# A change to a kernel

A Trainium2 kernel in raw Bass. Each change is traced through the code before it is run; then its result is given, and at the end why.

## The inputs

From the reference program:

~~~python
kernel_name = 'mk_early_fusion_d1_tok_img768_r4_66c0dc'
~~~

The reference program's inputs, by name, type and shape:

~~~text
x: float32 [16, 3, 128, 128]
txt: float32 [16, 32, 192]
L0_tok_conv_w: float32 [192, 3, 16, 16]
L0_tok_conv_b: float32 [192]
L0_tok_wq: float32 [192, 192]
L0_tok_bq: float32 [192]
L0_tok_wk: float32 [192, 192]
L0_tok_bk: float32 [192]
L0_tok_wv: float32 [192, 192]
L0_tok_bv: float32 [192]
L0_tok_wo: float32 [192, 192]
L0_tok_bo: float32 [192]
L0_attn_W_in: float32 [192, 768]
L0_attn_conv_w: float32 [4, 1, 384]
L0_attn_conv_b: float32 [384]
L0_attn_W_x: float32 [384, 80]
L0_attn_W_dt: float32 [48, 384]
L0_attn_b_dt: float32 [384]
L0_attn_A_log: float32 [384, 16]
L0_attn_D_param: float32 [384]
L0_attn_W_out: float32 [384, 192]
L0_ffn_w_in: float32 [1024, 192]
L0_ffn_g_in: float32 [192]
L0_ffn_w_out: float32 [192, 512]
L0_ffn_g_out: float32 [512]
~~~

## The kernel

This version passes the check below. Parts that the changes do not touch are left out, as marked.

~~~python
from contextlib import ExitStack
import math
import concourse.bass as bass
from concourse import mybir
F32 = mybir.dt.float32
BF16 = mybir.dt.bfloat16
ALU = mybir.AluOpType
ACT = mybir.ActivationFunctionType
AX = mybir.AxisListType
NB, NP, NT = 16, 64, 32
L = NP + NT
D = 192
F = 96
# ... lines 14 to 16 left out
PAIRS = NB // 2
GP = 512
DI, CT = 384, 3
NS = 16
RANK = 48
HB = NB // 2
HT = HB * L
FH = 512
KW = 4
MAGIC = 12582912.0
SMALL_T = 2.0 ** -8
# ... lines 28 to 38 stand in the diff
           ("x", 2), ("dt", 2), ("x", 3), ("dt", 3))
B_COUNT = {"turn": 2, "in": 6, "x": 2, "dt": 3}
B_FIRST = {w: sum(B_COUNT[v[0]] for v in B_ORDER[:i]) for i, w in enumerate(B_ORDER)}
B_ALL = 4 * sum(B_COUNT.values())
# ... lines 43 to 52 stand in the diff
        sems = {}
        def sem(name):
            if name not in sems:
                sems[name] = ctx.enter_context(nc.semaphore(name))
            return sems[name]
        CST = sb("cst_sb", [128, 262])
        ident, half_ident, headmask = CST[:, 0:128], CST[:, 128:256], CST[0:F, 256:262]
        v128 = sb("v128", [128, 69])
        convw = v128[:, 0:12].rearrange("p (m k) -> p m k", k=KW)
        convb, bdt, dpar = v128[:, 12:15], v128[:, 15:18], v128[:, 18:21]
# ... lines 63 to 68 stand in the diff
        diagD = sb("diagD", [128, CT, 128])
        v96 = sb("v96", [F, 8])
        w_in_sb = sb("w_in_sb", [F, 2, 2 * DI])
        w_xd_sb = sb("w_xd_sb", [128, CT, RANK])
        w_xbc_sb = sb("w_xbc_sb", [128, CT, 2 * NS])
        w_dt_sb = sb("w_dt_sb", [RANK, DI])
        w_out_sb = sb("w_out_sb", [128, CT, D])
        f_in_q = sb("f_in_q", [F, 2, 2 * FH], BF16)
        f_out_q = sb("f_out_q", [128, 4, D], BF16)
        g_in_bc = sb("g_in_bc", [F, D])
        g_out_bc = sb("g_out_bc", [F, FH])
        bo_bc = sb("bo_bc", [NP, D])
        ones = sb("ones", [128, 128])
        wsum = sb("wsum", [128, 2])
# ... lines 83 to 89 stand in the diff
        def carve(n, lanes=128, at=None):
            if at is not None:
                used[0] = at
            a = used[0]
            used[0] += n
            assert used[0] <= BIG, used[0]
            return big[0:lanes, a:a + n]
# ... lines 97 to 103 stand in the diff
        later = [group(GROUP0 + 2 * GROUP), group(2 * GROUP)]
        du = [group(GROUP0 + 3 * GROUP), group(3 * GROUP)]
        sres = [group(GATES), group(GATES + GROUP)]
        qT = carve(2048, F, at=0).rearrange("p (h m t) -> p h m t", h=2, m=2)
        kT = carve(2048, F).rearrange("p (h m t) -> p h m t", h=2, m=2)
        kbd = carve(2 * 2 * HPT * 128, F).rearrange("p (s m j t) -> p s m j t", s=2, m=2, j=HPT)
        prob = carve(2 * 768).rearrange("p (s c) -> p s c", s=2)
        pT = carve(2 * 768).rearrange("p (s g q) -> p s g q", s=2, g=6)
        vbd = carve(NB * 6 * 34).rearrange("p (b g c) -> p b g c", b=NB, g=6)
        ao = carve(2 * D).rearrange("p (s c) -> p s c", s=2)
        aoT = carve(256, F).rearrange("p (m t) -> p m t", m=2)
        smax = carve(2 * HEADS).rearrange("p (s c) -> p s c", s=2)
        rden = carve(2 * HEADS).rearrange("p (s c) -> p s c", s=2)
        wA = carve(4 * 2 * D, F).rearrange("p (w m n) -> p w m n", w=4, m=2)
        wq_sb, wk_sb, wv_sb, wo_sb = (wA[:, i] for i in range(4))
        f_in_raw = carve(2048, F)
        f_out_raw = carve(768)
        tT = carve(2048, F, at=GATES).rearrange("p (h m t) -> p h m t", h=2, m=2)
        f_tmp = carve(2048)
        xs = [carve(KT * GP, at=GROUP0 + i * KT * GP).rearrange("p (k t) -> p k t", k=KT) for i in range(2)]
        cw_sb = carve(KT * D).rearrange("p (k n) -> p k n", k=KT)
        def b_scratch(at):
            xn = carve(QB * D, L, at=at).rearrange("p (b c) -> p b c", b=QB)
            xnT = carve(2 * QT, F).rearrange("p (m t) -> p m t", m=2)
            xd = carve(QT, RANK)
            return xn, xnT, xd
        B_SIZE = QB * D + 3 * QT
        B_AT = [b_scratch(GATES - B_SIZE * (q + 1)) for q in range(4)]
        PRE_AT = GATES - 4 * B_SIZE
        pres = [carve(CT * QT, at=PRE_AT - CT * QT * (q + 1)).rearrange("p (m t) -> p m t", m=CT) for q in range(2)]
        late = sb("late", [128, 2, (CT + 1) * QT])
        pres += [late[:, i, 0:CT * QT].rearrange("p (m t) -> p m t", m=CT) for i in range(2)]
        B_AT[2:] = [(*B_AT[a][0:2], late[0:RANK, i, CT * QT:(CT + 1) * QT]) for i, a in enumerate((2, 0))]
        def part(groups, q, m=slice(0, CT)):
            return groups[q // 2][:, m, QT * (q % 2):QT * (q % 2) + QT]
        bcs = sb("bcs", [2 * NS, QT])
        bst = sb("bst", [L, QB, 6])
# ... lines 141 to 149 stand in the diff
        st = carve(4 * 20 * QB, L).rearrange("p (s k b) -> p s k b", s=4, k=20)
        dst = carve(4 * QB * 6, L).rearrange("p (s b c) -> p s b c", s=4, b=QB)
        dmv = carve(4 * QB * 2, L).rearrange("p (s b c) -> p s b c", s=4, b=QB)
        qTb = carve(4 * QB * D // 2, F).bitcast(BF16).rearrange("p (s b m t) -> p s b m t", s=4, b=QB, m=2)
        sq = carve(2 * FH // 2, L, at=RINGS).bitcast(BF16).rearrange("p (s c) -> p s c", s=2)
        y2T = carve(2 * 4 * L // 2).bitcast(BF16).rearrange("p (s g t) -> p s g t", s=2, g=4)
        yq = carve(2 * FH, L).rearrange("p (s c) -> p s c", s=2)
# ... lines 157 to 173 stand in the diff
            return bank((4, 6)[b % 2])
        FFN_OUT_BANK = bank(7)
        LOADS = {"x1": 1, "cw": 1, "v": 3, "qkv": 3, "wo": 2, "txt": 1, "ffn": 2, "mix": 5, "g": 2}
        block = ctx.enter_context(nc.Block())
        @block.sync
        def _(sp):
            def load(name, dst, src):
                sp.dma_start(dst, src).then_inc(sem("ld_" + name), 16)
# ... lines 182 to 191 left out
            load("wo", bo_bc[:, :], bo.partition_broadcast(NP))
# ... lines 193 to 197 left out
            load("mix", w_xbc_sb[:, :, :], w_xbc)
            load("mix", w_dt_sb[:, :], w_dt)
# ... lines 200 to 218 stand in the diff
                             h[:, QB * q:QB * (q + 1), :]).then_inc(sem("out_stored"), 16)
# ... lines 220 to 229 stand in the diff
                ins.then_inc(sem("pool_chain"), 1)
                pool.wait_ge(sem("pool_chain"), chain[0])
            link(nc.gpsimd.memset(minus_half[:, :], -0.5))
            link(nc.gpsimd.memset(vbd, 0.0))
            link(nc.gpsimd.memset(vbd[0:64, :, :, HD:HD + 1], 1.0))
# ... lines 235 to 237 left out
            for p in range(PAIRS):
# ... lines 239 to 242 left out
                nc.gpsimd.tensor_tensor(
                    kbd[:, p % 2],
                    kT[:, hf, :, c:c + 128].unsqueeze(2).broadcast_to([F, 2, HPT, 128]),
                    headmask.unsqueeze(1).unsqueeze(3).broadcast_to([F, 2, HPT, 128]),
                    ALU.mult).then_inc(sem("kbd_ready"), 1)
# ... lines 248 to 252 left out
            def series(q):
                t = part(later, q)
                pool.wait_ge(sem("tt_ready"), q + 1)
                link(nc.gpsimd.tensor_scalar(part(du, q), t, -0.5, 1.0, ALU.mult, ALU.add))
                nc.gpsimd.tensor_tensor(part(du, q), part(du, q), t, ALU.mult).then_inc(sem("series_ready"), 1)
            def times_u(q):
# ... lines 259 to 291 stand in the diff
            def rstd_in(q):
                v = st[:, q, 2]
                pool.wait_ge(sem("var_ready"), q + 1)
                nc.gpsimd.tensor_tensor(v, v, minus_half[0:L, :], ALU.pow).then_inc(sem("rstd_ready"), 1)
            def gain_in(q):
                pool.wait_ge(sem("ld_g"), 16 * LOADS["g"])
                pool.wait_ge(sem("xn_scaled"), q + 1)
                X = xq[:, q % 2]
                nc.gpsimd.tensor_tensor(X, X, g_in_bc[:, :].unsqueeze(1).broadcast_to([L, QB, D]), ALU.mult
                                        ).then_inc(sem("xg_ready"), 1)
            def gain_out(b):
                pool.wait_ge(sem("sq_done"), b + 1)
                y = yf[:, (b // QB) % 2, b % QB, :]
                nc.gpsimd.tensor_tensor(y, y, g_out_bc[:, :], ALU.mult).then_inc(sem("yg_ready"), 1)
# ... lines 306 to 309 left out
            for q in range(4):
                rsqrt_norm()
# ... lines 312 to 335 stand in the diff
                gain_out(QB * q + 1)
                if q == 0:
# ... lines 338 to 346 left out
        def _(pe):
# ... lines 348 to 350 left out
            for hf in range(2):
                if hf:
                    pe.wait_ge(sem("ld_x1"), 16)
                for m in range(2):
                    for k in range(KT):
                        if hf == 0 and m == 0 and k % 2 == 0:
                            pe.wait_ge(sem("ld_x0_%d" % k), 16)
                        ins = mm(bank(2 * hf + m)[0:F, :], cw_sb[:, k, F * m:F * (m + 1)], xs[hf][:, k, :],
# ... lines 359 to 361 left out
            mm(bank(7)[:, 0:2], ones[:, :], wsum[:, :], True, True).then_inc(sem("wsum_ps"), 1)
            pe.wait_ge(sem("ld_qkv"), 16 * LOADS["qkv"])
            at = 4
            for hf in range(2):
                pe.wait_ge(sem("qkv_sb"), 2 * hf + 2)
                for w in (wq_sb, wk_sb):
                    for m in range(2):
                        if at == 7:
                            pe.wait_ge(sem("wmean_ready"), 1)
                        if at >= 8:
                            pe.wait_ge(sem("qkv_sb"), at - 7)
# ... lines 373 to 455 left out
            def in_proj(q):
# ... lines 457 to 459 left out
                pe.wait_ge(sem("b_left"), B_FIRST["turn", q] + 2)
                for j in range(2 * CT):
                    k = B_FIRST["in", q] + j
# ... lines 463 to 465 left out
                    for m in range(2):
                        ins = mm(b_bank(k)[:, 0:QT], w_in_sb[:, m, 128 * j:128 * j + 128], xnT[:, m, :],
                                 m == 0, m == 1)
                    ins.then_inc(sem("b_ps"), 1)
            def x_proj(q):
                pe.wait_ge(sem("u_ready"), q + 1)
                for k, w, n in ((B_FIRST["x", q], w_xd_sb, RANK), (B_FIRST["x", q] + 1, w_xbc_sb, 2 * NS)):
                    bank_free(k)
                    for m in range(CT):
                        ins = mm(b_bank(k)[0:n, 0:QT], w[:, m, :], part(u, q, m), m == 0, m == CT - 1)
                    ins.then_inc(sem("b_ps"), 1)
            def dt_proj(q):
                pe.wait_ge(sem("b_left"), B_FIRST["x", q] + 1)
                for m in range(CT):
                    k = B_FIRST["dt", q] + m
# ... lines 481 to 503 stand in the diff
                    pe.wait_ge(sem(held[front_of(j)][0]), held[front_of(j)][1])
# ... lines 505 to 511 stand in the diff
                        t = L * ((2 * j + b2) % HB)
                        for m in range(CT):
                            ins = mm(o_[0:L, D * b2:D * b2 + D], sres[q // 2][:, m, t:t + L], w_out_sb[:, m, :],
# ... lines 515 to 524 left out
                    ins.then_inc(sem("q1T_ps"), 1)
            def ffn_in(b):
# ... lines 527 to 533 stand in the diff
                for n in range(2):
                    for m in range(2):
                        ins = mm(bank(g + n)[0:L, :], qTb[:, q, b % QB, m, :],
# ... lines 537 to 575 left out
                    turn_xn(0)
                    in_proj(0)
# ... lines 578 to 603 stand in the diff
            ffn_in(2)
            ffn_in(3)
# ... lines 606 to 609 left out
            for q in range(1, 4):
                for b in range(QB * q + 2, min(QB * q + 6, NB)):
# ... lines 612 to 617 left out
        def _(act):
            chain = [0]
            def link(ins):
                chain[0] += 1
                ins.then_inc(sem("act_chain"), 1)
                act.wait_ge(sem("act_chain"), chain[0])
            act.dma_start(cw_sb, cw).then_inc(sem("ld_cw"), 16)
            act.wait_ge(sem("ld_v"), 16 * LOADS["v"])
            av = Aneg[:, :, :].rearrange("p n m -> p (n m)")
            act.wait_ge(sem("alog_ready"), 1)
            nc.scalar.activation(av, av, ACT.Exp).then_inc(sem("expA"), 1)
            at = 0
            def evac(dst, bias):
                nonlocal at
                act.wait_ge(sem("qkv_ps"), at + 1)
                nc.scalar.activation(dst, bank(at % 8)[0:F, :], ACT.Identity, bias=bias).then_inc(sem("qkv_sb"), 1)
# ... lines 634 to 643 left out
            for hf in range(2):
                for s in range(2):
                    act.wait_ge(sem("qkv_ps"), at + 1)
# ... lines 647 to 653 left out
                    at += 1
            def turned(q):
                for m in range(2):
                    k = B_FIRST["turn", q] + m
                    act.wait_ge(sem("b_ps"), k + 1)
                    nc.scalar.activation(B_AT[q][1][:, m, :], b_bank(k)[0:F, 0:QT], ACT.Copy).then_inc(sem("b_left"), 1)
            def in_proj(q):
                for j in range(CT):
                    k = B_FIRST["in", q] + j
                    act.wait_ge(sem("b_ps"), k + 1)
                    nc.scalar.activation(part(du, q, j), b_bank(k)[:, 0:QT], ACT.Copy)
                    nc.scalar.activation(part(u, q, j), b_bank(k)[:, 0:QT], ACT.Identity, bias=convb[:, j:j + 1],
                                         scale=convw[:, j, KW - 1:KW]).then_inc(sem("b_left"), 1)
                for j in range(CT):
                    k = B_FIRST["in", q] + CT + j
                    act.wait_ge(sem("b_ps"), k + 1)
                    nc.scalar.activation(part(sres, q, j), b_bank(k)[:, 0:QT], ACT.Silu).then_inc(sem("b_left"), 1)
            def silu_u(q):
                act.wait_ge(sem("conv_done"), q + 1)
                nc.scalar.activation(part(u, q), part(u, q), ACT.Silu).then_inc(sem("u_ready"), 1)
            def x_proj(q):
                xd = B_AT[q][2]
                act.wait_ge(sem("b_ps"), B_FIRST["x", q] + 1)
                nc.scalar.activation(xd, b_bank(B_FIRST["x", q])[0:RANK, 0:QT], ACT.Copy).then_inc(sem("b_left"), 1)
                act.wait_ge(sem("b_ps"), B_FIRST["x", q] + 2)
                if q:
                    act.wait_ge(sem("bc_stored"), 32 * q)
# ... lines 681 to 687 stand in the diff
                    k = B_FIRST["dt", q] + m
                    act.wait_ge(sem("b_ps"), k + 1)
                    nc.scalar.activation(pres[q][:, m, :], b_bank(k)[:, 0:QT], ACT.Identity, bias=bdt[:, m:m + 1])
                    nc.scalar.activation(part(later, q, m), b_bank(k)[:, 0:QT], ACT.Abs, bias=bdt[:, m:m + 1]
                                         ).then_inc(sem("b_left"), 1)
                act.wait_ge(sem("b_left"), B_FIRST["dt", q] + 3)
            def logs(q):
# ... lines 695 to 713 stand in the diff
                    act.wait_ge(sem("sq_done"), b - 1)
                nc.scalar.activation(sq[:, b % 2], yf[:, (b // QB) % 2, b % QB, :], ACT.Square,
                                     accum_out=st[:, b // QB, 9, b % QB:b % QB + 1]).then_inc(sem("sq_done"), 1)
            def scale_in(q):
                act.wait_ge(sem("shift_ready"), q + 1)
                for b in range(QB):
                    ins = nc.scalar.activation(xq[:, q % 2, b, :], h[:, QB * q + b, :], ACT.Identity,
                                               bias=st[:, q, 1, b:b + 1], scale=st[:, q, 2, b:b + 1])
                ins.then_inc(sem("xn_scaled"), 1)
            def quant_in(q):
                act.wait_ge(sem("q1_scale"), q + 1)
                for b in range(QB):
                    X = xq[:, q % 2, b, :]
                    ins = nc.scalar.activation(X, X, ACT.Identity, bias=magic[0:L, 0:1], scale=st[:, q, 6, b:b + 1])
                    if b % 2:
                        ins.then_inc(sem("q1_ready"), 1)
            def q1_out(q):
                for j in (2 * q, 2 * q + 1):
                    act.wait_ge(sem("q1T_ps"), j + 1)
                    nc.scalar.activation(
                        qTb[:, q, 2 * (j % 2):2 * (j % 2) + 2].rearrange("p b m t -> p (b m t)"),
                        front_bank(j)[0:F, 0:4 * L], ACT.Identity, bias=magic[0:F, 1:2]).then_inc(sem("q1T_sb"), 1)
            def silu_gate(b):
# ... lines 737 to 739 left out
                nc.scalar.activation(sg[:, b % 2, :], bank(gate_banks(b) + 1)[0:L, :], ACT.Silu,
                                     scale=st[:, b // QB, 8, b % QB:b % QB + 1]).then_inc(sem("sg_ready"), 1)
            def q2_out(b):
# ... lines 743 to 745 left out
                nc.scalar.activation(y2T[:, b % 2].rearrange("p g t -> p (g t)"), q2T_bank(b)[:, 0:4 * L], ACT.Identity,
                                     bias=magic[:, 1:2]).then_inc(sem("q2T_sb"), 1)
# ... lines 748 to 750 left out
            for i in range(PAIRS + 4):
# ... lines 752 to 757 left out
                if 0 <= p < PAIRS:
# ... lines 759 to 761 left out
                    nc.scalar.activation(pT[:, p % 2].rearrange("p g q -> p (g q)"), bank(2, 2)[:, 0:768], ACT.Copy
                                         ).then_inc(sem("pT_sb"), 1)
                p = i - 3
                if 0 <= p < PAIRS:
# ... lines 766 to 768 left out
                    for m in range(2):
                        ins = nc.scalar.activation(aoT[:, m, :], bank(5)[0:F, 128 * m:128 * m + 128], ACT.Identity,
                                                   bias=v96[:, 6 + m:7 + m])
# ... lines 772 to 778 left out
            for q in range(3):
# ... lines 780 to 787 left out
                    dt_proj(q)
                    logs(q)
# ... lines 790 to 816 stand in the diff
                if q == 0:
                    silu_gate(0)
# ... lines 819 to 839 left out
                    quant_in(2)
                    q1_out(2)
# ... lines 842 to 852 stand in the diff
                ins.then_inc(sem("dve_chain"), 1)
                dve.wait_ge(sem("dve_chain"), chain[0])
# ... lines 855 to 860 left out
            V.memset(ones[:, :], 1.0)
            V.memset(guard[:, :], HALF_LN_GUARD)
            V.memset(magic[:, 0:1], MAGIC)
            V.memset(magic[:, 1:2], -MAGIC)
            link(V.memset(keep[:, :], 1.0))
            link(V.memset(keep[:, :].rearrange("p (b l) -> p b l", b=QB)[:, :, L - 1:L], 0.0))
# ... lines 867 to 873 stand in the diff
            V.tensor_reduce(wsum[0:F, 0:1], f_in_raw, AX.X, ALU.add, apply_absolute_value=True)
            V.tensor_reduce(wsum[:, 1:2], f_out_raw, AX.X, ALU.add, apply_absolute_value=True
                            ).then_inc(sem("wsum_ready"), 1)
# ... lines 877 to 882 stand in the diff
                            ).then_inc(sem("wmean_ready"), 1)
            dve.wait_ge(sem("wmean_ready"), 1)
            link(V.reciprocal(wscale[:, :], wmean[:, :]))
            for raw, n, lanes, i, quantized in ((f_in_raw, 2048, F, 0, f_in_q[:, :, :]), (f_out_raw, 768, 128, 1, f_out_q[:, :, :])):
                tmp = f_tmp[0:lanes, 0:n]
                link(V.tensor_scalar(tmp, raw, wscale[0:lanes, i:i + 1], MAGIC, ALU.mult, ALU.add))
                link(V.tensor_scalar(tmp, tmp, MAGIC, -1.0, ALU.subtract, ALU.max))
                link(V.tensor_scalar(quantized.rearrange("p m n -> p (m n)"), tmp, 1.0, None, ALU.min))
            dve.wait_ge(sem("ld_wo"), 16 * LOADS["wo"])
            def softmax_in(p):
                sc = bank(0, 2)[:, :].rearrange("p (m c) -> p m c", m=2)[:, :, 0:HPT * NP].rearrange(
# ... lines 894 to 896 left out
                link(V.tensor_reduce(mx, sc, AX.X, ALU.max))
                if p >= 2:
                    dve.wait_ge(sem("pT_ps"), p - 1)
                V.tensor_tensor(prob[:, p % 2].rearrange("p (m j t) -> p m j t", m=2, j=HPT), sc,
                                mx.unsqueeze(3).broadcast_to([128, 2, HPT, NP]), ALU.subtract
                                ).then_inc(sem("s_read"), 1)
            def softmax_out(p):
                ov = bank(4)[:, 0:HEADS * 17].rearrange("p (h c) -> p h c", c=17)
                dve.wait_ge(sem("o_ps"), p + 1)
                link(V.reciprocal(rden[:, p % 2, :], ov[:, :, HD]))
# ... lines 907 to 911 left out
            def add_bo(p):
                dve.wait_ge(sem("wo_ps"), p + 1)
                V.tensor_tensor(h[0:NP, 2 * p:2 * p + 2, :], bank(6)[0:NP, 0:2 * D].rearrange("p (b c) -> p b c", b=2),
                                bo_bc[:, :].unsqueeze(1).broadcast_to([NP, 2, D]), ALU.add).then_inc(sem("h_sb"), 1)
            def norm(q):
# ... lines 917 to 928 left out
                for b in range(QB):
                    ins = V.tensor_scalar(xn[:, b, :], h[:, QB * q + b, :], rstd[:, b:b + 1], nmr[:, b:b + 1],
                                          ALU.mult, ALU.add)
                ins.then_inc(sem("xn_ready"), 1)
            def conv(q):
                for j in range(CT):
                    dve.wait_ge(sem("b_left"), B_FIRST["in", q] + 1 + j)
                    xi = part(du, q, j).rearrange("p (b l) -> p b l", b=QB)
                    xv = part(u, q, j).rearrange("p (b l) -> p b l", b=QB)
                    for s in range(1, KW):
                        ins = V.scalar_tensor_tensor(xv[:, :, s:L], xi[:, :, 0:L - s], convw[:, j, KW - 1 - s:KW - s],
                                                     xv[:, :, s:L], ALU.mult, ALU.add)
                        if s < KW - 1:
                            link(ins)
                ins.then_inc(sem("conv_done"), 1)
            def softplus(q):
                dl = part(delta, q)
                dve.wait_ge(sem("lg_ready"), q + 1)
                for m in range(CT):
                    ins = V.scalar_tensor_tensor(part(delta, q, m), part(later, q, m), SMALL_T, part(delta, q, m),
                                                 ALU.is_ge, ALU.mult)
                link(ins)
                dve.wait_ge(sem("series_ready"), q + 1)
                link(V.tensor_tensor(dl, part(du, q), dl, ALU.max))
                for m in range(CT):
                    V.scalar_tensor_tensor(part(delta, q, m), pres[q][:, m, :], 0.0, part(delta, q, m), ALU.max, ALU.add
                                           ).then_inc(sem("delta_ready"), 1)
                for m in range(CT):
# ... lines 957 to 996 stand in the diff
                for j in range(2):
                    b = QB * q + 2 * j
                    dve.wait_ge(sem("op_ps"), 2 * q + j + 1)
                    V.tensor_tensor(h[:, b:b + 2, :], front_bank(2 * q + j)[0:L, 0:2 * D].rearrange(
                        "p (b c) -> p b c", b=2), h[:, b:b + 2, :], ALU.add).then_inc(sem("h_mid"), 1)
# ... lines 1002 to 1004 left out
                link(ins)
                for b in range(QB):
                    ins = V.bn_aggr(dmv[:, q, b, :], dst[:, q, b, :])
                link(ins)
                V.tensor_scalar(S[:, 2], dmv[:, q, :, 1], 1.0 + RMS_EPS, RMS_EPS * LN_EPS, ALU.mult, ALU.add
                                ).then_inc(sem("var_ready"), 1)
            def shift_in(q):
                S = st[:, q]
                dve.wait_ge(sem("rstd_ready"), q + 1)
                V.scalar_tensor_tensor(S[:, 1], dmv[:, q, :, 0], -1.0, S[:, 2], ALU.mult, ALU.mult
                                       ).then_inc(sem("shift_ready"), 1)
            def max_in(q):
                S = st[:, q]
                dve.wait_ge(sem("xg_ready"), q + 1)
                link(V.tensor_reduce(S[:, 3], xq[:, q % 2], AX.X, ALU.max, apply_absolute_value=True))
                link(V.tensor_scalar(S[:, 4], S[:, 3], Q_EPS, None, ALU.max))
                link(V.reciprocal(S[:, 5], S[:, 4]))
                V.tensor_scalar(S[:, 8], S[:, 4], wmean[0:L, 0:1], 1.0 / 127.0, ALU.mult, ALU.mult)
                V.tensor_scalar(S[:, 6], S[:, 5], 127.0, None, ALU.mult).then_inc(sem("q1_scale"), 1)
# ... lines 1024 to 1027 left out
            def mean_square(q):
# ... lines 1029 to 1032 left out
                V.tensor_scalar(S[:, 11], S[:, 11], 1.0 / FH, RMS_EPS, ALU.mult, ALU.add).then_inc(sem("msq_ready"), 1)
# ... lines 1034 to 1049 left out
            def quant_out(b):
# ... lines 1051 to 1054 left out
                V.tensor_scalar(yq[:, b % 2, :], yf[:, q % 2, b % QB, :], st[:, q, 15, b % QB:b % QB + 1], MAGIC,
                                ALU.mult, ALU.add).then_inc(sem("q2_ready"), 1)
            def finish(b):
                dve.wait_ge(sem("f2_ps"), b + 1)
                V.scalar_tensor_tensor(h[:, b, :], FFN_OUT_BANK[0:L, 0:D], st[:, b // QB, 16, b % QB:b % QB + 1],
                                       h[:, b, :], ALU.mult, ALU.add).then_inc(sem("h_final"), 1)
# ... lines 1061 to 1073 left out
            conv(1)
            conv(2)
            softplus(0)
# ... lines 1077 to 1104 stand in the diff
                times_up(b + 1)
                if q == 0:
# ... lines 1107 to 1199 left out
~~~

## The check

Each version is built for the chip and then run in the instruction-level simulator with its race detector on. The run must end, and the outputs must be finite and agree with the reference within bounds. A version can fail by a data race, a semaphore race, a deadlock, NaN or inf, wrong values, a read of memory that it has not written, or a refusal by the build. The simulator fills memory that was never written with NaN and refuses most reads of bytes that still belong to an earlier tile.

## Change 1, to the kernel above

~~~diff
--- before.py
+++ after.py
@@ -28,11 +28,14 @@
 LN_EPS, RMS_EPS, Q_EPS = 1e-5, 1e-6, 1e-5
 HALF_LN_GUARD = 0.5 * 12.0 * math.log(10.0)
 A_LOG_TOP = 80.0
-UNITS = 2 * CT
-TURNS = NS // 2
-POOL_C = (False, True, True, False, False, False)
 QB = 4
 QT = QB * L
+NQ = NB // QB
+STEPS = NQ * NS
+RING = 4
+PAIR = 2
+A_LOG_LOW = -80.0
+EDGE_DECAY = 256.0
 B_ORDER = (("turn", 0), ("in", 0), ("turn", 1), ("in", 1),
            ("turn", 2), ("x", 0), ("in", 2), ("dt", 0),
            ("turn", 3), ("x", 1), ("dt", 1), ("in", 3),
@@ -43,10 +46,11 @@
 SCORES0_AT = 2
 NORM_STEPS, IN0_STEP, CONV0_STEP = (7, 9), 8, 11
 GROUP = CT * HT
-BIG = 10 * GROUP + 3 * UNITS * HT
+STEP = CT * QT
+BIG = 10 * GROUP + 3 * RING * STEP
 def early_fusion(nc, x_cols, txt, cw, vec96, wq, wk, wv, wo, bo, vec128, w_in, w_xd, w_xbc, w_dt, w_out,
                  f_in, f_out, g_in, g_out, cst, out):
-    bc_dram = nc.dram_tensor("bc_rows", (2, NS, 2, HT), F32).ap()
+    bc_dram = nc.dram_tensor("bc_rows", (NQ, NS, 2, QT), F32).ap()
     with ExitStack() as ctx:
         def sb(name, shape, dt=F32):
             return ctx.enter_context(nc.sbuf_tensor(name, shape, dt))
@@ -63,6 +67,7 @@
         alog = v128[:, 21:69]
         Aneg = sb("Aneg", [128, NS, CT])
         Ahalf = sb("Ahalf", [128, NS, CT])
+        edge = sb("edge", [128, CT])
         guard = sb("guard", [128, 1])
         magic = sb("magic", [128, 2])
         minus_half = sb("minus_half", [128, QB])
@@ -83,7 +88,7 @@
         wmean = sb("wmean", [128, 2])
         wscale = sb("wscale", [128, 2])
         h = sb("h", [L, NB, D])
-        bc = sb("bc", [128, 2, 2, HT])
+        bc = sb("bc", [128, RING, 2, QT])
         keep = sb("keep", [128, QT])
         big = sb("big", [128, BIG])
         used = [0]
@@ -97,7 +102,7 @@
         def group(at):
             return carve(GROUP, at=at).rearrange("p (m t) -> p m t", m=CT)
         RINGS = 4 * GROUP
-        GATES = RINGS + 3 * UNITS * HT
+        GATES = RINGS + 3 * RING * STEP
         GROUP0 = GATES + 2 * GROUP
         u = [group(GROUP0), group(0)]
         delta = [group(GROUP0 + GROUP), group(GROUP)]
@@ -141,9 +146,8 @@
         bmv = sb("bmv", [L, QB, 2])
         rstd = sb("rstd", [L, QB])
         nmr = sb("nmr", [L, QB])
-        aR = carve(UNITS * HT, at=RINGS).rearrange("p (s b l) -> p s b l", s=UNITS, b=HB)
-        gR = carve(UNITS * HT).rearrange("p (s b l) -> p s b l", s=UNITS, b=HB)
-        vR = carve(UNITS * HT).rearrange("p (s t) -> p s t", s=UNITS)
+        gR = carve(RING * STEP, at=RINGS + RING * STEP).rearrange("p (s m t) -> p s m t", s=RING, m=CT)
+        vR = carve(RING * STEP).rearrange("p (s m t) -> p s m t", s=RING, m=CT)
         xq = carve(2 * QB * D, L, at=GROUP0).rearrange("p (s b c) -> p s b c", s=2, b=QB)
         sg = carve(2 * FH, L).rearrange("p (s c) -> p s c", s=2)
         yf = carve(2 * QB * FH, L).rearrange("p (s b c) -> p s b c", s=2, b=QB)
@@ -157,17 +161,22 @@
         PS = ctx.enter_context(nc.psum_tensor("PS", [128, 8 * 512], F32))
         def bank(i, n=1):
             return PS[:, 512 * i:512 * (i + n)]
-        Y_PIECES = (((0, 512), (512, 768)), ((768, 1024), (1024, 1536)), ((1536, 2048), (2048, 2304)))
+        def y_of(m):
+            return bank(m)[:, 0:QT]
+        y_all = bank(0, CT).rearrange("p (m t) -> p m t", m=CT)[:, :, 0:QT]
+        def state_of(m):
+            return bank(CT + m)[:, 0:QT]
+        pair_states = bank(CT, PAIR).rearrange("p (m t) -> p m t", m=PAIR)[:, :, 0:QT]
         def b_bank(k):
             return bank(b_bank_of(k))
         def b_bank_of(k):
             if k < B_FIRST["turn", 1]:
                 return (7, 0, 1)[k % 3]
-            return k % 8 if k < B_FIRST["x", 2] else 5 + k % 3
+            return k % 8 if k < B_FIRST["x", 2] else 6 + k % 2
         def gate_banks(b):
             return 2 * (b % 2)
         def front_of(j):
-            return 5 + j % 2 if j < HB // 2 else 5
+            return 6 + j % 2 if j < HB - 2 else 5
         def front_bank(j):
             return bank(front_of(j))
         def q2T_bank(b):
@@ -200,19 +209,14 @@
             load("mix", w_out_sb[:, :, :], w_out)
             load("g", g_in_bc[:, :], g_in.partition_broadcast(F))
             load("g", g_out_bc[:, :], g_out.partition_broadcast(F))
-            for hf in range(2):
-                sp.wait_ge(sem("bc_stored"), 64 * (hf + 1))
-                with sp.Fori(0, TURNS) as i:
-                    free = i + hf * TURNS + 1
-                    for s in range(2):
-                        sp.wait_ge(sem("v_ready%d" % (CT * s + CT - 1)), free)
-                        sp.dma_start(bc[:, s, 0, :], bc_dram[hf, i * 2 + s, 0].partition_broadcast(128)
-                                     ).then_inc(sem("b_here%d" % s), 16)
-                    for s in range(2):
-                        for r in range(CT * s, CT * s + CT):
-                            sp.wait_ge(sem("c_done%d" % r), free)
-                        sp.dma_start(bc[:, s, 1, :], bc_dram[hf, i * 2 + s, 1].partition_broadcast(128)
-                                     ).then_inc(sem("c_here%d" % s), 16)
+            for g in range(STEPS):
+                if g % NS == 0:
+                    sp.wait_ge(sem("bc_stored"), 32 * (g // NS + 1))
+                if g >= RING:
+                    sp.wait_ge(sem("pair_c_done"), g - RING + 1)
+                    sp.wait_ge(sem("last_c_done"), g - RING + 1)
+                sp.dma_start(bc[:, g % RING], bc_dram[g // NS, g % NS].partition_broadcast(128)
+                             ).then_inc(sem("bc_here%d" % (g % RING)), 16)
             for q in range(NB // QB):
                 sp.wait_ge(sem("h_final"), QB * (q + 1))
                 sp.dma_start(out[QB * q:QB * (q + 1)].rearrange("b l d -> l b d"),
@@ -220,10 +224,6 @@
             sp.wait_ge(sem("out_stored"), 16 * (NB // QB))
         @block.gpsimd
         def _(pool):
-            for r in range(UNITS):
-                pool.sem_inc(sem("v_ready%d" % r), 1)
-                if POOL_C[r]:
-                    pool.sem_inc(sem("c_done%d" % r), 1)
             chain = [0]
             def link(ins):
                 chain[0] += 1
@@ -259,33 +259,31 @@
                 pool.wait_ge(sem("delta_ready"), CT * (q + 1))
                 nc.gpsimd.tensor_tensor(part(du, q), part(delta, q), part(u, q), ALU.mult).then_inc(sem("du_ready"), 1)
                 pool.wait_ge(sem("du_ready"), q + 1)
-            def turns(hf, first, last):
-                with pool.Fori(first, last) as i:
-                    free = i + hf * TURNS + 1
-                    here = free + 1
-                    def du_b(r):
-                        s, m = r // CT, r % CT
-                        if m == 0:
-                            pool.wait_ge(sem("b_here%d" % s), free * 16)
-                        pool.wait_ge(sem("y_acc%d" % r), free)
-                        nc.gpsimd.tensor_tensor(vR[:, r, :], du[hf][:, m, :], bc[:, s, 0, :],
-                                                ALU.mult).then_inc(sem("v_ready%d" % r), 1)
-                    def times_c(r):
-                        s = r // CT
-                        pool.wait_ge(sem("c_here%d" % s), free * 16)
-                        pool.wait_ge(sem("hg_done%d" % r), here)
-                        nc.gpsimd.tensor_tensor(vR[:, r, :], vR[:, r, :], bc[:, s, 1, :],
-                                                ALU.mult).then_inc(sem("c_done%d" % r), 1)
-                    lead = 4
-                    for r in range(UNITS + lead):
-                        if r < UNITS:
-                            du_b(r)
-                        if r >= lead and POOL_C[r - lead]:
-                            times_c(r - lead)
-                pool.wait_ge(sem("v_ready%d" % (UNITS - 1)), hf * TURNS + last + 1)
-                for r in range(UNITS):
-                    if POOL_C[r]:
-                        pool.wait_ge(sem("c_done%d" % r), hf * TURNS + last + 1)
+            def edges(q):
+                pool.wait_ge(sem("later_ready"), CT * (q + 1))
+                pool.wait_ge(sem("edge_ready"), 1)
+                d = part(delta, q).rearrange("p m (b l) -> p m b l", b=QB)[:, :, :, 0]
+                nc.gpsimd.tensor_tensor(d, ones[:, 0:CT * QB].rearrange("p (m b) -> p m b", m=CT),
+                                        edge[:, :].unsqueeze(2).broadcast_to([128, CT, QB]), ALU.mult
+                                        ).then_inc(sem("edges_in"), 1)
+            def times_b(g):
+                q, r = g // NS, g % RING
+                pool.wait_ge(sem("bc_here%d" % r), 16 * (g // RING + 1))
+                if g >= RING:
+                    pool.wait_ge(sem("y_acc"), g - RING + 1)
+                nc.gpsimd.tensor_tensor(vR[:, r], part(du, q), bc[:, r, 0:1, :].broadcast_to([128, CT, QT]),
+                                        ALU.mult).then_inc(sem("v_ready"), 1)
+            def times_c(g):
+                r = g % RING
+                pool.wait_ge(sem("pair_done"), g + 1)
+                nc.gpsimd.tensor_tensor(vR[:, r, 0:PAIR], vR[:, r, 0:PAIR],
+                                        bc[:, r, 1:2, :].broadcast_to([128, PAIR, QT]), ALU.mult
+                                        ).then_inc(sem("pair_c_done"), 1)
+            def steps(first, last):
+                for g in range(first, last):
+                    if g + 2 < STEPS:
+                        times_b(g + 2)
+                    times_c(g)
             def rsqrt_norm():
                 rsqrt(rstd[:, :])
                 pool.wait_ge(sem("rs_out"), turns_rs[0])
@@ -312,24 +310,32 @@
             for q in range(2):
                 series(q)
                 times_u(q)
+            edges(0)
+            edges(1)
             pool.wait_ge(sem("edges_set"), 1)
             pool.wait_ge(sem("b_left"), B_FIRST["x", 2])
-            turns(0, 0, 4)
+            times_b(0)
+            times_b(1)
+            steps(0, 16)
             series(2)
-            turns(0, 4, 5)
+            steps(16, 20)
             times_u(2)
-            turns(0, 5, 7)
+            steps(20, 22)
+            edges(2)
+            steps(22, 28)
             series(3)
-            turns(0, 7, TURNS)
+            steps(28, 32)
             times_u(3)
-            turns(1, 0, 3)
+            steps(32, 34)
+            edges(3)
+            steps(34, 44)
             rstd_in(0)
-            turns(1, 3, 4)
+            steps(44, 48)
             gain_in(0)
             rstd_in(1)
-            turns(1, 4, 5)
+            steps(48, 52)
             gain_in(1)
-            turns(1, 5, TURNS)
+            steps(52, STEPS)
             rstd_in(2)
             for q in range(4):
                 gain_out(QB * q)
@@ -481,23 +487,24 @@
                     bank_free(k)
                     mm(b_bank(k)[:, 0:QT], w_dt_sb[:, 128 * m:128 * m + 128], B_AT[q][2], True, True
                        ).then_inc(sem("b_ps"), 1)
-            def start_y(hf):
-                if hf:
-                    pe.wait_ge(sem("yg_done"), CT)
+            def start_y(q):
+                if q:
+                    pe.wait_ge(sem("yg_done"), q)
                 for m in range(CT):
-                    for c0, c1 in Y_PIECES[m]:
-                        pe.matmul(PS[:, c0:c1], diagD[:, m, :], u[hf][:, m, c0 - HT * m:c1 - HT * m],
-                                  start=(c0 != HT), stop=False, skip_group_check=True)
-            def turns(hf, first, last):
-                with pe.Fori(first, last) as i:
-                    here = i + hf * TURNS + 2
-                    for r in range(UNITS):
-                        m = r % CT
-                        pe.wait_ge(sem("c_done%d" % r), here)
-                        for c0, c1 in Y_PIECES[m]:
-                            ins = pe.matmul(PS[:, c0:c1], half_ident, vR[:, r, c0 - HT * m:c1 - HT * m],
-                                            start=False, stop=True, skip_group_check=True)
-                        ins.then_inc(sem("y_acc%d" % r), 1)
+                    pe.matmul(y_of(m), diagD[:, m, :], part(u, q, m), start=True, stop=False, skip_group_check=True)
+            def steps(first, last):
+                for g in range(first, last):
+                    r = g % RING
+                    if g % NS == 0:
+                        start_y(g // NS)
+                    for m in range(CT):
+                        if m == 0:
+                            pe.wait_ge(sem("pair_c_done"), g + 1)
+                        if m == PAIR:
+                            pe.wait_ge(sem("last_c_done"), g + 1)
+                        ins = pe.matmul(y_of(m), half_ident, vR[:, r, m], start=False, stop=True,
+                                        skip_group_check=True)
+                    ins.then_inc(sem("y_acc"), 1)
             held = {}
             def front(j, reader):
                 if front_of(j) in held:
@@ -505,7 +512,7 @@
                 held[front_of(j)] = (reader, j + 1)
                 return front_bank(j)
             def out_proj(q):
-                pe.wait_ge(sem("yg_done"), CT * (q // 2) + CT)
+                pe.wait_ge(sem("yg_done"), q + 1)
                 for j in (2 * q, 2 * q + 1):
                     o_ = front(j, "h_mid")
                     for b2 in range(2):
@@ -527,7 +534,7 @@
                 q = b // QB
                 pe.wait_ge(sem("q1T_sb"), b // 2 + 1)
                 if b == 0:
-                    pe.wait_ge(sem("yg_done"), 2 * CT)
+                    pe.wait_ge(sem("yg_done"), NQ)
                 if b >= 2:
                     pe.wait_ge(sem("yf_ready"), b - 1)
                 g = gate_banks(b)
@@ -578,26 +585,22 @@
             for what, q in B_ORDER[2:B_ORDER.index(("dt", 2))]:
                 {"turn": turn_xn, "in": in_proj, "x": x_proj, "dt": dt_proj}[what](q)
             pe.wait_ge(sem("b_left"), B_FIRST["x", 2])
-            for r in range(UNITS):
-                pe.sem_inc(sem("y_acc%d" % r), 1)
-            start_y(0)
+            steps(0, 2)
             dt_proj(2)
-            turns(0, 0, 3)
+            steps(2, 12)
             x_proj(3)
-            turns(0, 3, 5)
+            steps(12, 20)
             dt_proj(3)
-            turns(0, 5, TURNS)
-            start_y(1)
+            steps(20, 36)
             pe.wait_ge(sem("b_left"), B_ALL)
-            turns(1, 0, 1)
             out_proj(0)
-            turns(1, 1, 2)
+            steps(36, 40)
             out_proj(1)
-            turns(1, 2, 6)
+            steps(40, 54)
             turn_q1(0)
-            turns(1, 6, 7)
+            steps(54, 60)
             turn_q1(1)
-            turns(1, 7, TURNS)
+            steps(60, STEPS)
             ffn_in(0)
             ffn_in(1)
             out_proj(2)
@@ -681,7 +684,7 @@
                 nc.scalar.activation(bcs[:, :], b_bank(B_FIRST["x", q] + 1)[0:2 * NS, 0:QT], ACT.Copy).then_inc(sem("b_left"), 1)
                 act.wait_ge(sem("b_left"), B_FIRST["x", q] + 2)
                 for s in range(2):
-                    act.dma_start(bc_dram[q // 2, :, s, QT * (q % 2):QT * (q % 2) + QT],
+                    act.dma_start(bc_dram[q, :, s, :],
                                   bcs[NS * s:NS * (s + 1), :]).then_inc(sem("bc_stored"), 16)
             def dt_proj(q):
                 for m in range(CT):
@@ -695,19 +698,31 @@
                 nc.scalar.activation(part(later, q), part(later, q), ACT.Exp, scale=-1.0).then_inc(sem("tt_ready"), 1)
                 act.wait_ge(sem("tt_ready"), q + 1)
                 nc.scalar.activation(part(delta, q), part(later, q), ACT.Ln, bias=1.0).then_inc(sem("lg_ready"), 1)
-            def turns(hf, first, last):
-                with act.Fori(first, last) as i:
-                    free = i + hf * TURNS + 1
-                    for r in range(UNITS):
-                        s, m = r // CT, r % CT
-                        dl = delta[hf][:, m, :].rearrange("p (b l) -> p b l", b=HB)
-                        lt = later[hf][:, m, :].rearrange("p (b l) -> p b l", b=HB)
-                        act.wait_ge(sem("scan_done%d" % r), free)
-                        nc.scalar.activation(aR[:, r, :, 1:L], dl[:, :, 1:L], ACT.Exp,
-                                             scale=Aneg[:, i * 2 + s, m:m + 1]).then_inc(sem("a_ready%d" % r), 1)
-                        act.wait_ge(sem("hg_done%d" % r), free)
-                        nc.scalar.activation(gR[:, r, :, 0:L - 1], lt[:, :, 1:L], ACT.Tanh, bias=guard[:, :],
-                                             scale=Ahalf[:, i * 2 + s, m:m + 1]).then_inc(sem("g_ready%d" % r), 1)
+            def steps(first, last):
+                for g in range(first, last):
+                    q, n, r = g // NS, g % NS, g % RING
+                    if n == 0:
+                        act.wait_ge(sem("edges_in"), q + 1)
+                        act.wait_ge(sem("later_ready"), CT * (q + 1))
+                    def decay(m):
+                        nc.scalar.activation(state_of(m), part(delta, q, m), ACT.Exp, scale=Aneg[:, n, m:m + 1]
+                                             ).then_inc(sem("a_ready%d" % m), 1)
+                    def guards(m):
+                        lt = part(later, q, m).rearrange("p (b l) -> p b l", b=QB)
+                        return nc.scalar.activation(
+                            gR[:, r, m].rearrange("p (b l) -> p b l", b=QB)[:, :, 0:L - 1], lt[:, :, 1:L], ACT.Tanh,
+                            bias=guard[:, :], scale=Ahalf[:, n, m:m + 1])
+                    if g:
+                        act.wait_ge(sem("pair_done"), g)
+                    for m in range(PAIR):
+                        decay(m)
+                    for m in range(PAIR):
+                        ins = guards(m)
+                    ins.then_inc(sem("g_pair"), 1)
+                    guards(PAIR).then_inc(sem("g_last"), 1)
+                    if g:
+                        act.wait_ge(sem("last_c_done"), g)
+                    decay(PAIR)
             def square(b):
                 act.wait_ge(sem("yf_ready"), b + 1)
                 if b >= 2:
@@ -790,27 +805,25 @@
                 if q == 1:
                     in_proj(3)
             act.wait_ge(sem("edges_set"), 1)
-            turns(0, 0, 3)
+            steps(0, 12)
             silu_u(3)
             dt_proj(2)
             logs(2)
-            turns(0, 3, 5)
+            steps(12, 20)
             x_proj(3)
-            turns(0, 5, 6)
+            steps(20, 24)
             dt_proj(3)
             logs(3)
-            turns(0, 6, TURNS)
-            act.wait_ge(sem("later_ready"), 4 * CT)
-            turns(1, 0, 4)
+            steps(24, 48)
             scale_in(0)
-            turns(1, 4, 5)
+            steps(48, 52)
             scale_in(1)
-            turns(1, 5, 6)
+            steps(52, 56)
             quant_in(0)
-            turns(1, 6, 7)
+            steps(56, 60)
             q1_out(0)
             quant_in(1)
-            turns(1, 7, TURNS)
+            steps(60, STEPS)
             q1_out(1)
             for q in range(4):
                 b = QB * q
@@ -842,11 +855,6 @@
             outs(3)
         @block.vector
         def _(dve):
-            for r in range(UNITS):
-                dve.sem_inc(sem("scan_done%d" % r), 1)
-                dve.sem_inc(sem("hg_done%d" % r), 1)
-                if not POOL_C[r]:
-                    dve.sem_inc(sem("c_done%d" % r), 1)
             chain = [0]
             def link(ins):
                 chain[0] += 1
@@ -867,7 +875,7 @@
             link(V.memset(wsum[:, :], 0.0))
             dve.wait_ge(sem("ld_v"), 16 * LOADS["v"])
             av = Aneg[:, :, :].rearrange("p n m -> p (n m)")
-            V.tensor_scalar(av, alog, A_LOG_TOP, None, ALU.min).then_inc(sem("alog_ready"), 1)
+            V.tensor_scalar(av, alog, A_LOG_TOP, A_LOG_LOW, ALU.min, ALU.max).then_inc(sem("alog_ready"), 1)
             for m in range(CT):
                 V.tensor_scalar(diagD[:, m, :], ident, dpar[:, m:m + 1], None, ALU.mult)
             dve.wait_ge(sem("ld_ffn"), 16 * LOADS["ffn"])
@@ -877,6 +885,9 @@
             dve.wait_ge(sem("expA"), 1)
             link(V.tensor_scalar(av, av, -1.0, None, ALU.mult))
             V.tensor_scalar(Ahalf[:, :, :].rearrange("p n m -> p (n m)"), av, 0.5, None, ALU.mult)
+            link(V.tensor_reduce(edge[:, :], Aneg[:, :, :].rearrange("p n m -> p m n"), AX.X, ALU.max))
+            link(V.reciprocal(edge[:, :], edge[:, :]))
+            V.tensor_scalar(edge[:, :], edge[:, :], -EDGE_DECAY, None, ALU.mult).then_inc(sem("edge_ready"), 1)
             dve.wait_ge(sem("wsum_ps"), 1)
             V.tensor_scalar(wmean[:, 0:1], bank(7)[:, 0:1], 1.0 / (2 * FH * D), Q_EPS, ALU.mult, ALU.max)
             V.tensor_scalar(wmean[:, 1:2], bank(7)[:, 1:2], 1.0 / (FH * D), Q_EPS, ALU.mult, ALU.max
@@ -957,40 +968,44 @@
                     dve.wait_ge(sem("delta_ready"), CT * q + m + 1)
                     V.tensor_tensor_scan(part(later, q, m)[:, ::-1], keep[:, ::-1], part(delta, q, m)[:, ::-1],
                                          0.0, ALU.mult, ALU.add).then_inc(sem("later_ready"), 1)
-            def turns(hf, first, last):
-                with dve.Fori(first, last) as i:
-                    free = i + hf * TURNS + 1
-                    here = free + 1
-                    def scan(r):
-                        v = vR[:, r, :]
-                        dve.wait_ge(sem("a_ready%d" % r), free)
-                        dve.wait_ge(sem("v_ready%d" % r), here)
-                        V.tensor_tensor_scan(v, aR[:, r].rearrange("p b l -> p (b l)"), v, 0.0, ALU.mult, ALU.add
-                                             ).then_inc(sem("scan_done%d" % r), 1)
-                    def guarded(r):
-                        v = vR[:, r, :]
-                        dve.wait_ge(sem("g_ready%d" % r), free)
-                        dve.wait_ge(sem("scan_done%d" % r), here)
-                        V.scalar_tensor_tensor(v, gR[:, r].rearrange("p b l -> p (b l)"), 1.0, v, ALU.add, ALU.mult
-                                               ).then_inc(sem("hg_done%d" % r), 1)
-                    def times_c(r):
-                        s, v = r // CT, vR[:, r, :]
-                        dve.wait_ge(sem("c_here%d" % s), free * 16)
-                        dve.wait_ge(sem("hg_done%d" % r), here)
-                        V.tensor_tensor(v, v, bc[:, s, 1, :], ALU.mult).then_inc(sem("c_done%d" % r), 1)
-                    for r in range(UNITS + 2):
-                        if r < UNITS:
-                            scan(r)
-                        if 0 <= r - 1 < UNITS:
-                            guarded(r - 1)
-                        if 0 <= r - 2 < UNITS and not POOL_C[r - 2]:
-                            times_c(r - 2)
-            def gate(hf):
-                for m in range(CT):
-                    dve.wait_ge(sem("y_acc%d" % (CT + m)), TURNS * (hf + 1) + 1)
-                for m in range(CT):
-                    V.tensor_tensor(sres[hf][:, m, :], PS[:, HT * m:HT * (m + 1)], sres[hf][:, m, :], ALU.mult
-                                    ).then_inc(sem("yg_done"), 1)
+            def scan(g, m):
+                h_ = state_of(m)
+                dve.wait_ge(sem("a_ready%d" % m), g + 1)
+                dve.wait_ge(sem("v_ready"), g + 1)
+                V.tensor_tensor_scan(h_, h_, vR[:, g % RING, m, :], 0.0, ALU.mult, ALU.add
+                                     ).then_inc(sem("scan_done%d" % m), 1)
+            def guard_pair(g):
+                r = g % RING
+                dve.wait_ge(sem("g_pair"), g + 1)
+                for m in range(PAIR):
+                    dve.wait_ge(sem("scan_done%d" % m), g + 1)
+                V.scalar_tensor_tensor(vR[:, r, 0:PAIR], gR[:, r, 0:PAIR], 1.0, pair_states, ALU.add, ALU.mult
+                                       ).then_inc(sem("pair_done"), 1)
+            def guard_last(g):
+                h_ = state_of(PAIR)
+                dve.wait_ge(sem("g_last"), g + 1)
+                dve.wait_ge(sem("scan_done%d" % PAIR), g + 1)
+                V.scalar_tensor_tensor(h_, gR[:, g % RING, PAIR], 1.0, h_, ALU.add, ALU.mult
+                                       ).then_inc(sem("last_done"), 1)
+            def times_c(g):
+                r = g % RING
+                dve.wait_ge(sem("bc_here%d" % r), 16 * (g // RING + 1))
+                dve.wait_ge(sem("last_done"), g + 1)
+                V.tensor_tensor(vR[:, r, PAIR], state_of(PAIR), bc[:, r, 1, :], ALU.mult
+                                ).then_inc(sem("last_c_done"), 1)
+            def steps(first, last):
+                for g in range(first, last):
+                    scan(g, 0)
+                    if g:
+                        guard_last(g - 1)
+                    scan(g, 1)
+                    if g:
+                        times_c(g - 1)
+                    guard_pair(g)
+                    scan(g, PAIR)
+            def gate(q):
+                dve.wait_ge(sem("y_acc"), NS * (q + 1))
+                V.tensor_tensor(part(sres, q), y_all, part(sres, q), ALU.mult).then_inc(sem("yg_done"), 1)
             dve.wait_ge(sem("ld_g"), 16 * LOADS["g"])
             def stats_in(q):
                 S = st[:, q]
@@ -1077,28 +1092,33 @@
             softplus(1)
             dve.wait_ge(sem("b_left"), B_FIRST["in", 3])
             dve.wait_ge(sem("later_ready"), 2 * CT)
-            link(V.memset(aR[:, :, :, 0:1], 0.0))
-            V.memset(gR[:, :, :, L - 1:L], 1.0).then_inc(sem("edges_set"), 1)
+            V.memset(gR.rearrange("p s m (b l) -> p (s m b) l", l=L)[:, :, L - 1:L], 1.0).then_inc(sem("edges_set"), 1)
             conv(3)
-            turns(0, 0, 4)
+            steps(0, 16)
             softplus(2)
-            turns(0, 4, 7)
+            steps(16, 18)
+            gate(0)
+            steps(18, 28)
             softplus(3)
-            turns(0, 7, TURNS)
-            gate(0)
-            turns(1, 0, 2)
+            steps(28, 34)
+            gate(1)
+            steps(34, 40)
             stats_in(0)
-            turns(1, 2, 3)
+            steps(40, 44)
             shift_in(0)
             stats_in(1)
-            turns(1, 3, 4)
+            steps(44, 48)
             shift_in(1)
-            turns(1, 4, 5)
+            steps(48, 50)
+            gate(2)
+            steps(50, 52)
             max_in(0)
-            turns(1, 5, 6)
+            steps(52, 56)
             max_in(1)
-            turns(1, 6, TURNS)
-            gate(1)
+            steps(56, STEPS)
+            guard_last(STEPS - 1)
+            times_c(STEPS - 1)
+            gate(3)
             for q in range(4):
                 b = QB * q
                 times_up(b)
~~~

### Trace

**Step 1. The diff, hunk by hunk.**
- Constants: UNITS, TURNS and POOL_C go. NQ=4, STEPS=64, RING=4, PAIR=2, A_LOG_LOW and EDGE_DECAY come in.
- BIG is written with the new constants and `bc_dram` changes shape; `edge` is new; `bc` becomes four slots.
- `aR` goes, and `gR` and `vR` get slots of three channel blocks by 384.
- PSUM: y in banks 0-2, states in banks 3-5, `b_bank_of` becomes `6 + k % 2` from `("x", 2)` on, `front_of` uses 6/7 and then 5.
- SP: a loop of 64 loads on `bc_here0..3`.
- Pool: priming increments go; `edges`, `times_b`, `times_c`, `steps` and a new schedule.
- PE: `start_y` per quarter, `steps`, new placing of `dt_proj`, `x_proj`, `out_proj`, `turn_q1`.
- ACT: `bc_dram` index, `steps` with decays into PSUM, new schedule.
- DVE: priming goes, A_log clamp, `edge`, scan and guard functions, `gate(q)`, new schedule.

**Step 2. Space and overlays.** STEP = 3·384 = 1152, so 3·RING·STEP = 13824 columns. The old 3·6·768 is also 13824. `bc` is 4·2·384 = 3072 columns against 2·2·768 = 3072. Only `edge` adds 12 bytes. `gR` starts at RINGS+4608 and `vR` at RINGS+9216, the old offsets. `sq`, `y2T` and `yq` take 512+384+1024 = 1920 columns from RINGS, below `gR`.

**Step 3. Edge values.** Is `edge` ready when Pool reads it? `edges` waits on `edge_ready`, raised by the last of three DVE instructions, the first two linked. `ones` was set earlier on the same DVE queue. The value is 256/min|A|, so position 0 decays by at most exp(-256), which is zero in fp32. Does this spoil `delta` for another reader? `later_ready` ≥ 3(q+1) covers the reverse scans, and each `times_u(q)` precedes `edges(q)` on Pool and waits for `du_ready`. That holds for q=2 (before g=20, edges at g=22) and q=3 (before g=32, edges at g=34).

**Step 4. Operands in PSUM.** `scan` has one PSUM input, `h_`, and one SBUF input. `guard_pair` reads `gR` and `pair_states`; `times_c` on DVE reads `state_of(PAIR)` and `bc`. Each has one PSUM input and the writes are fp32. Pool touches only SBUF. The Trainium skill's PSUM page allows this. ACT and DVE alternate on banks 3 and 4 through `a_ready0/1` and `pair_done`, and on bank 5 through `a_ready2` and `last_c_done`. In y banks 0-2, `start=True` is used once per bank and quarter, after `yg_done` ≥ q.

**Step 5. Ring counts.** g=0: `times_b(0)` needs `bc_here0` ≥ 16. g=4: `times_b(4)` needs `bc_here0` ≥ 32 and `y_acc` ≥ 1. SP reloads slot 0 for g=4 after `pair_c_done` ≥ 1 and `last_c_done` ≥ 1. g=63: slot 3 needs 16·16 = 256, and 16 loads land there. In isolation the loop advances. DVE ends with `guard_last(63)` and `times_c(63)`, so `last_c_done` reaches 64.

**Step 6. Indices of the projection banks.** B_ORDER puts four `turn`, four `in`, two `x` and two `dt` before `("x", 2)`: 8+24+4+6 = 42. Then x2 holds k=42,43 and dt2 holds k=44,45,46.
With the new `6 + k % 2`: 42→6, 43→7, 44→6, 45→7, 46→6.
With the old `5 + k % 3`: 42→5, 43→6, 44→7, 45→5, 46→6. There the three dt2 outputs had three different banks, and their earlier users were x2 or older.
So dt2 now needs bank 6 twice, for k=44 and k=46. Who empties k=44 before k=46 is written?

**Step 7. The readers of dt2.** ACT's `dt_proj(2)` reads each k after `b_ps` ≥ k+1 and raises `b_left`. It stands in the new ACT schedule as `steps(0, 12)`, `silu_u(3)`, `dt_proj(2)`. On ACT's queue k=44 is therefore not read until steps 0..11 have been issued, past their waits.

**Step 8. PE's position.** The PE schedule is `steps(0, 2)`, `dt_proj(2)`, `steps(2, 12)`. Inside `dt_proj(2)` each m runs `bank_free(k)` and then the matmul. The body of `bank_free` is left out. Its call guards the reuse of `b_bank(k)`; for k=46 a guard of that kind needs `b_left` ≥ 45, the reading of k=44. PE stops there with `y_acc` = 2.

**Step 9. Can the others finish 12 steps with y_acc = 2?**
- Pool at g=3 runs `times_b(5)`: needs `y_acc` ≥ 2, met.
- Pool at g=4 runs `times_b(6)` before `times_c(4)`: needs `y_acc` ≥ 6-4+1 = 3, not met. `v_ready` stays at 6.
- DVE finishes `guard_pair(5)` and `scan(5, 2)`. `scan(6, 0)` needs `v_ready` ≥ 7 and stops. `times_c(5)` stands behind it, so `last_c_done` stays at 5.
- ACT at g=6 passes `pair_done` ≥ 6 and issues two decays and the guards. Then `act.wait_ge(sem("last_c_done"), g)` needs 6 and stops.
ACT never reaches step 7, far short of 12, so it never reads k=44.

The circle is: PE waits for ACT's `b_left` 45; ACT waits for DVE's `last_c_done` 6; DVE waits for Pool's `v_ready` 7; Pool waits for PE's `y_acc` 3. PE's `steps(2, 12)` stands behind the bank wait. No timing breaks this.

**Step 10. Was this free before?** Old PE also issued `dt_proj(2)` ahead of `turns(0, 0, 3)`, while ACT read it after its turns. But k=44,45,46 in banks 7, 5, 6 needed only x2's and earlier evacuations, so PE went on. The loss of bank 5 to the states removes that freedom.

**Step 11. The alternative for the unseen helper.** If `bank_free` counted a fixed distance of three, k=46 would wait only for `b_left` ≥ 44, and PE would overwrite bank 6 while k=44 is unread. That would be a race with ACT, not a stop. The helper had to serve (7,0,1), k%8 and 5+k%3 in the base code, so looking up the last user of the bank is far the likelier form.

**Step 12. Remaining places.** `front_of` now gives j=4,5 banks 6 and 7, which `q2T_bank` and FFN_OUT_BANK also use. The order of `turn_q1(2)` against the FFN output is in left-out lines, so it stays open. j=6,7 use bank 5 only after `yg_done` 4. `out_proj(0)` comes after `b_left` ≥ B_ALL, so banks 6 and 7 are empty by then. dt3 is k=49,50,51 in banks 7, 6, 7 and has the same shape: PE at g=20, ACT at g=24. Pool's `times_b(24)` would need `y_acc` 21, a second circle of the same kind.

**Step 13. Weighing.** The arithmetic, operands and overlays hold. The first fault met is the third matmul of `dt_proj(2)`: two banks for three outputs, with the reader twelve steps away. Given a guard that tracks the bank, the stop is certain on every schedule and comes before any output. The forecast is a deadlock, with a race on bank 6 as the lesser possibility.

Verdict before the run: it deadlocks (chance of passing: 4 in 100).

### Result

The version deadlocked.

~~~text
DeadlockException: Deadlock detected!
simulate(): machine quiescent with 55 timeline(s) still parked — deadlock:
  core 0 I-1338: parked on SemWait { wait: SyncWait { sync_type: semaphore, id: 135, ant_name: Some("b_left"), wait_mode: sem_ge_imm, wait_value: Some(45), wait_reg: None }, receive_overhead_ns: 29 }
  core 0 I-2366: parked on SemWait { wait: SyncWait { sync_type: semaphore, id: 117, ant_name: Some("last_c_done"), wait_mode: sem_ge_imm, wait_value: Some(6), wait_reg: None }, receive_overhead_ns: 8 }
[cut]
~~~

## Trying a fix

Steps 8 and 9 found it: the message's `b_left` 45 is the likely bank wait for k=46, and `last_c_done` 6 is ACT's at g=6. The cut hides the rest. PE must issue `dt_proj(2)` with `y_acc` between 8 and 11, so ACT can finish g=11.

~~~diff
--- before.py
+++ after.py
@@ -586,7 +586,7 @@
                 {"turn": turn_xn, "in": in_proj, "x": x_proj, "dt": dt_proj}[what](q)
             pe.wait_ge(sem("b_left"), B_FIRST["x", 2])
-            steps(0, 2)
+            steps(0, 10)
             dt_proj(2)
-            steps(2, 12)
+            steps(10, 12)
             x_proj(3)
             steps(12, 20)
~~~

ACT's g=11 needs `v_ready` 12, hence `y_acc` 8; PE now stops with 10. PE's first ten steps need only `last_c_done` 10, which ACT's g=10 permits. For dt3, ACT's g=23 needs `times_b(23)` and `y_acc` 20, exactly what PE has, so step 12's second circle does not close. The open risk is banks 6 and 7 for j=4 and 5 against left-out FFN lines. Chance of passing: 77 in 100.

The patched version passed the check.

The run confirms that PE, stopping with `y_acc` 10 in place of 2, lets ACT reach `dt_proj(2)`; the patched version was not run on a chip. The patch cures the circle and keeps the ring and the two-bank rotation. It gives up the early start of dt2's first two matmuls. Placements at 8 or 9 were not run. `dt_proj(3)` stayed after `steps(12, 20)` and passed, so it needs no mending.

## Why change 1 failed

The rule is the code's: a wait must be satisfiable by work that is not queued behind it. Before the change, `5 + k % 3` gave the three dt2 outputs three different banks, so none of them waited for ACT to read another.

A chip would hang too: the Trainium skill's hang page names unsatisfiable semaphore waits as a usual cause.

The trace in hindsight. Steps 6 to 9 decided it. Step 12 is false in claiming for dt3 "a second circle of the same kind". ACT reaches `dt_proj(3)` after g=23, which needs `last_c_done` 23, `v_ready` 24 and so `times_b(23)`. That needs `y_acc` 20, exactly what PE has raised after `steps(12, 20)`; `times_b(24)` is not needed. The patched version leaves that placement alone and passed.

Step 8 rested on the left-out body of `bank_free`. The printed wait value fits a guard that tracks the bank and speaks against step 11's fixed distance of three. Step 12's doubt about banks 6 and 7 late in the kernel rests on left-out lines; the patched version, with the same `front_of`, met no error there.

To carry over. When a change shrinks a bank rotation shared by two engines, take each output that reuses a bank, and count whether the reader's queue can reach the earlier output in that bank with only the ring slots that the blocked writer has already released.
